# A change to a kernel

A Trainium2 kernel in Tile. Each change is traced through the code before it is run; then its result is given, and at the end why.

## The inputs

From the reference program:

~~~python
kernel_name = 'mk_metaformer_d2_conv_nhwc96_c025c0'
~~~

The reference program's inputs, by name, type and shape:

~~~text
x: float32 [8, 128, 128, 96]
L0_conv_w1: float32 [192, 96]
L0_conv_soa1_scale: float32 [1]
L0_conv_soa1_bias: float32 [1]
L0_conv_cw0: float32 [16, 9, 192, 2]
L0_conv_cw1: float32 [8, 4, 192, 2]
L0_conv_cw2: float32 [24, 13, 192, 2]
L0_conv_sp_w: float32 [48, 96]
L0_conv_bn_gamma: float32 [48]
L0_conv_bn_beta: float32 [48]
L0_conv_bn_mean: float32 [48]
L0_conv_bn_var: float32 [48]
L0_conv_fc1: float32 [36, 144]
L0_conv_mlp_scale: float32 [1]
L0_conv_mlp_bias: float32 [1]
L0_conv_fc2: float32 [576, 36]
L0_conv_w2: float32 [96, 192]
L0_ffn_W1: float32 [384, 96]
L0_ffn_b1: float32 [384]
L0_ffn_W2: float32 [96, 384]
L0_ffn_b2: float32 [96]
L1_conv_W_in: float32 [384, 96]
L1_conv_conv_w: float32 [192, 1, 3, 3]
L1_conv_conv_b: float32 [192]
L1_conv_x_proj_weight: float32 [2, 38, 192]
L1_conv_dt_projs_weight: float32 [2, 192, 6]
L1_conv_dt_projs_bias: float32 [2, 192]
L1_conv_A_logs: float32 [384, 16]
L1_conv_Ds: float32 [384]
L1_conv_W_out: float32 [96, 192]
L1_ffn_W1: float32 [384, 96]
L1_ffn_b1: float32 [384]
L1_ffn_W2: float32 [96, 384]
L1_ffn_b2: float32 [96]
~~~

## The kernel

This version passes the check below. Parts that the changes do not touch are left out, as marked.

~~~python
from contextlib import ExitStack
import concourse.bass as bass
import concourse.tile as tile
from concourse import mybir
from concourse.bass import ds
from concourse.masks import make_identity
from concourse._compat import with_exitstack
F32 = mybir.dt.float32
F16 = mybir.dt.float16
BF16 = mybir.dt.bfloat16
F8 = mybir.dt.float8e5
AF = mybir.ActivationFunctionType
ALU = mybir.AluOpType
PSUM = bass.MemoryType.PSUM
DRAM = bass.MemoryType.DRAM
B, H, W, C = 8, 128, 128, 96
L = H * W
M = 192
NS = 3
CWH = (16, 8, 24)
CWW = (9, 4, 13)
SC, RH = 48, 36
KW = 65
FF = 384
NST = 16
NR = 6
TC = 1024
NCH = L // TC
HB = TC // W
# ... lines 30 to 36 stand in the diff
    v = ap.rearrange("(p o) -> p o", o=1)
    return v if p0 is None else v[p0:p1]
def row(ap, parts):
    n = ap.shape[0]
    return ap.rearrange("(o c) -> o c", o=1).to_broadcast([parts, n])
def layer_norm(nc, pool, x, out, eps, mhalf):
    st = pool.tile([128, TG, 6], F32, tag="ln_st", name="ln_st")
    mv = pool.tile([128, TG, 2], F32, tag="ln_mv", name="ln_mv")
    for j in range(TG):
        nc.vector.bn_stats(st[:, j, :], x[:, j, :])
        nc.vector.bn_aggr(mv[:, j, :], st[:, j, :])
    ve = pool.tile([128, TG], F32, tag="ln_ve", name="ln_ve")
    nc.vector.tensor_scalar(ve, mv[:, :, 1], eps, None, ALU.add)
    rs = pool.tile([128, TG], F32, tag="ln_rs", name="ln_rs")
    nc.gpsimd.tensor_tensor(rs, ve, mhalf, ALU.pow)
    for j in range(TG):
        nc.vector.tensor_scalar(
            out[:, j, :],
            x[:, j, :],
            mv[:, j, 0:1],
            rs[:, j : j + 1],
            ALU.subtract,
            ALU.mult,
            saturate=False,
        )
class Ffn:
    def __init__(self, nc, cpool, lpool, name, w1t, b1, w2t, b2, ident8, mhalf):
        self.nc, self.ident8, self.mhalf = nc, ident8, mhalf
        w1f = lpool.tile([C, FF], F32, name=f"{name}_w1f")
        nc.sync.dma_start(w1f, w1t)
        self.w1 = cpool.tile([C, FF], F8, name=f"{name}_w1")
        nc.vector.tensor_copy(self.w1, w1f, saturate=False)
# ... lines 69 to 79 left out
        nc.sync.dma_start(b2f, row(b2, 128))
        b28 = lpool.tile([128, C], F8, name=f"{name}_b28")
        nc.vector.tensor_copy(b28, b2f, saturate=False)
        self.b2 = cpool.tile([128, 1, C], F32, name=f"{name}_b2")
        nc.vector.tensor_copy(self.b2[:, 0, :], b28)
    def __call__(self, pool, psum, x, out, tags):
# ... lines 86 to 96 left out
        nc.scalar.activation(xt, pt, AF.Copy, saturate=False)
        hq = pool.tile([128, FF // 128, nt], F8, tag="ff_hq", name="ff_hq")
        for k in range(FF // 128):
            ph = psum.tile([128, nt], F32, tag=th, name="ff_ph")
            nc.tensor.matmul(ph, self.w1[:, k * 128 : (k + 1) * 128], xt, start=True, stop=True)
            h1 = pool.tile([128, nt], F16, tag="ff_h1", name="ff_h1")
            nc.scalar.copy(h1, ph)
            h2 = pool.tile([128, nt], F16, tag="ff_h2", name="ff_h2")
            nc.vector.tensor_scalar(h2, h1, self.b1[:, k : k + 1], 0.0, ALU.add, ALU.max)
            nc.vector.tensor_copy(hq[:, k, :], h2, saturate=False)
        py = psum.tile([128, TG, C], F32, tag=ty, name="ff_py")
# ... lines 108 to 117 left out
        nc.scalar.copy(y1, py)
        y2 = pool.tile([128, TG, C], F16, tag="ff_y2", name="ff_y2")
        nc.gpsimd.tensor_tensor(y2, y1, self.b2.to_broadcast([128, TG, C]), ALU.add)
        nc.gpsimd.tensor_tensor(out, x, y2, ALU.add)
def upsample_filters(tc, p, tall):
    nc = tc.nc
    with ExitStack() as ctx:
        one = ctx.enter_context(tc.tile_pool(name="up1", bufs=1))
        two = ctx.enter_context(tc.tile_pool(name="up2", bufs=3))
        psum = ctx.enter_context(tc.tile_pool(name="upp", bufs=4, space=PSUM))
# ... lines 128 to 131 left out
        for s, src in enumerate((p.cw0, p.cw1, p.cw2)):
            nc.sync.dma_start(cw[32 * s : 32 * s + CWW[s], 0 : CWH[s], :], src)
        cwv = cw.rearrange("p h (m c) -> p h m c", c=2)
        G = 3
        for g in range(M // G):
            ps = psum.tile([96, G, 2, KW], F32, tag="up", name="up")
            for i in range(G):
                for c in range(2):
                    for s in range(NS):
                        q = slice(32 * s, 32 * s + CWW[s])
# ... lines 142 to 149 left out
            nc.scalar.copy(t, ps.rearrange("p g c k -> p g (c k)"))
            nc.sync.dma_start(tall[:, g * G : (g + 1) * G, :], t)
def layer0(tc, p, tall, x2d, xcd, zsd):
    nc = tc.nc
    with ExitStack() as ctx:
        cp = ctx.enter_context(tc.tile_pool(name="l0c", bufs=1))
        wk = ctx.enter_context(tc.tile_pool(name="l0w", bufs=2))
        psum = ctx.enter_context(tc.tile_pool(name="l0p", bufs=2, space=PSUM))
        ident = cp.tile([128, 128], F32, name="ident")
        make_identity(nc, ident)
        ident8 = cp.tile([128, 128], F8, name="ident8")
        nc.vector.tensor_copy(ident8, ident, saturate=False)
        mhalf = cp.tile([128, TG], F32, name="mhalf")
        nc.vector.memset(mhalf, -0.5)
        def load(name, src, shape):
            t = cp.tile(shape, F32, name=name)
            nc.sync.dma_start(t, src)
            return t
        cos = load("cos", p.cos, [128, 128])
        sin = load("sin", p.sin, [128, 128])
        fw = load("fw", p.fw, [128, 2 * KW])
        iw = load("iw", p.iw, [128, 128])
        rht = load("rht", p.rht, [96, 128])
        w1 = load("w1", p.w1t, [C, M])
        w2 = load("w2", p.w2t.rearrange("(k p) c -> p k c", p=C), [C, 2, C])
        spw = load("spw", p.spt, [C, SC])
        fc1a = load("fc1a", p.fc1t[0:C, :], [C, RH])
        fc1b = load("fc1b", p.fc1t[C : C + SC, :], [SC, RH])
        fc2 = load("fc2", p.fc2t, [RH, NS * M])
        win = load("win", p.wint, [C, 4 * C])
        s1 = load("s1", row(p.soa1_scale, 128), [128, 1])
        s1b = load("s1b", row(p.soa1_bias, 128), [128, 1])
        ms = load("ms", row(p.mlp_scale, RH), [RH, 1])
        mb = load("mb", row(p.mlp_bias, RH), [RH, 1])
        gam = load("gam", col(p.bn_gamma), [SC, 1])
        bet = load("bet", col(p.bn_beta), [SC, 1])
        bmean = load("bmean", col(p.bn_mean), [SC, 1])
        bvar = load("bvar", col(p.bn_var), [SC, 1])
        bns = cp.tile([SC, 1], F32, name="bns")
        nc.vector.tensor_scalar(bns, bvar, 1e-5, None, ALU.add)
        nc.gpsimd.tensor_tensor(bns, bns, mhalf[:SC, 0:1], ALU.pow)
        nc.vector.tensor_tensor(bns, bns, gam, ALU.mult)
        bnb = cp.tile([SC, 1], F32, name="bnb")
        nc.vector.tensor_tensor(bnb, bmean, bns, ALU.mult)
        nc.vector.tensor_tensor(bnb, bet, bnb, ALU.subtract)
        with tc.tile_pool(name="l0f", bufs=1) as lp:
            ffn = Ffn(nc, cp, lp, "f0", p.f0_w1t, p.f0_b1, p.f0_w2t, p.f0_b2, ident8, mhalf)
        img = cp.tile([128, M, H], F32, name="img")
        gacc = cp.tile([C, NTG], F32, name="gacc")
        sacc = cp.tile([SC, NTG], F32, name="sacc")
        rsel = cp.tile([96, M, 1], F32, name="rsel")
        with tc.For_i(0, B, 1) as b:
            for g in range(NTG):
                xt = wk.tile([128, TG, C], F32, tag="x", name="xt", bufs=3)
                nc.sync.dma_start(
                    xt,
                    p.x[ds(b, 1), g * TG : (g + 1) * TG, :, :].rearrange("o h w c -> w (o h) c"),
# ... lines 207 to 210 left out
                for j in range(TG):
                    nc.tensor.transpose(pt[:, j * 128 : (j + 1) * 128], xn[:, j, :], ident)
                xnt = wk.tile([C, TG * 128], F32, tag="xnt", name="xnt")
                nc.scalar.activation(xnt, pt, AF.Copy, accum_out=gacc[:, g : g + 1])
                pp = psum.tile([SC, TG * 128], F32, tag="p2", name="pp")
                nc.tensor.matmul(pp, spw, xnt, start=True, stop=True)
                sj = wk.tile([SC, TG * 128], F32, tag="sj", name="sj")
                nc.scalar.activation(
                    sj, pp, AF.Relu, bias=bnb, scale=bns, accum_out=sacc[:, g : g + 1]
                )
                for jj in range(TG // 2):
                    px = psum.tile([128, 2, M], F32, tag="p1", name="px")
                    for j in range(2):
                        h = 2 * jj + j
                        nc.tensor.matmul(
                            px[:, j, :], xnt[:, h * 128 : (h + 1) * 128], w1, start=True, stop=True
                        )
                    r = wk.tile([128, 2, M], F32, tag="r", name="r")
                    nc.scalar.activation(r, px, AF.Relu)
                    q = wk.tile([128, 2, M], F32, tag="q", name="q")
                    nc.vector.scalar_tensor_tensor(q, r, s1, r, ALU.mult, ALU.mult)
                    h = g * TG + 2 * jj
                    nc.gpsimd.tensor_scalar(
                        img[:, :, h : h + 2].rearrange("p m h -> p h m"), q, s1b, None, ALU.add
# ... lines 235 to 237 left out
            gm = wk.tile([C, 1], F32, tag="gm", name="gm")
            nc.vector.tensor_scalar(gm, gs, 1.0 / L, None, ALU.mult)
# ... lines 240 to 242 left out
            nc.vector.tensor_scalar(sm, ss, 1.0 / L, None, ALU.mult)
            ph = psum.tile([RH, 1], F32, tag="p0", name="ph")
            nc.tensor.matmul(ph, fc1a, gm, start=True, stop=False)
# ... lines 246 to 249 left out
            nc.vector.scalar_tensor_tensor(h2, hr, ms, hr, ALU.mult, ALU.mult)
            hm = wk.tile([RH, 1], F32, tag="hm", name="hm")
            nc.vector.tensor_tensor(hm, h2, mb, ALU.add)
            hb = wk.tile([RH, 96], F32, tag="hb", name="hb")
            nc.vector.tensor_copy(hb, hm.to_broadcast([RH, 96]))
            lg = wk.tile([96, NS, M], F32, tag="lg", name="lg", bufs=1)
            for s in range(NS):
                pl = psum.tile([96, M], F32, tag="p1", name="pl")
                nc.tensor.matmul(pl, hb, fc2[:, s * M : (s + 1) * M], start=True, stop=True)
                nc.scalar.copy(lg[:, s, :], pl)
            mx = wk.tile([96, M], F32, tag="mx", name="mx", bufs=1)
            nc.vector.tensor_tensor(mx, lg[:, 0, :], lg[:, 1, :], ALU.max)
            nc.vector.tensor_tensor(mx, mx, lg[:, 2, :], ALU.max)
            for s in range(NS):
                nc.vector.tensor_tensor(lg[:, s, :], lg[:, s, :], mx, ALU.subtract)
            nc.scalar.activation(lg, lg, AF.Exp)
            sw = wk.tile([96, M], F32, tag="sw", name="sw", bufs=1)
            nc.vector.tensor_tensor(sw, lg[:, 0, :], lg[:, 1, :], ALU.add)
            nc.vector.tensor_tensor(sw, sw, lg[:, 2, :], ALU.add)
            nc.vector.reciprocal(sw, sw)
            for s in range(NS):
                q = slice(32 * s, 32 * s + 32)
                nc.vector.tensor_tensor(rsel[q, :, 0], lg[q, s, :], sw[q, :], ALU.mult)
            G = 3
            for g in range(M // G):
                m0 = g * G
                tm = wk.tile([96, G, 2 * KW], F32, tag="tm", name="tm", bufs=3)
                nc.sync.dma_start(tm, tall[:, m0 : m0 + G, :])
                tr = wk.tile([96, G, 2 * KW], F32, tag="tr", name="tr")
                nc.gpsimd.tensor_tensor(
                    tr, tm, rsel[:, m0 : m0 + G, :].to_broadcast([96, G, 2 * KW]), ALU.mult
# ... lines 281 to 284 left out
                nc.scalar.copy(cb.rearrange("p g c k -> p g (c k)"), pc)
# ... lines 286 to 289 left out
                nc.scalar.copy(sp[:, :, 0 : 2 * KW], pw)
                nc.vector.tensor_scalar(
                    sp[:, :, 2 * KW : 3 * KW], pw[:, :, 0:KW], -1.0, None, ALU.mult
# ... lines 293 to 298 left out
                nc.vector.tensor_tensor(
                    yr, pf, cb[:, :, 0:1, :].to_broadcast([128, G, 2, KW]), ALU.mult
                )
                yi = wk.tile([128, G, 2, KW], F32, tag="yi", name="yi")
                nc.vector.tensor_tensor(
                    yi, pf, cb[:, :, 1:2, :].to_broadcast([128, G, 2, KW]), ALU.mult
# ... lines 305 to 307 left out
                nc.gpsimd.tensor_tensor(la[:, :, 0:KW], yr[:, :, 0, :], yi[:, :, 1, :], ALU.subtract)
                nc.gpsimd.tensor_tensor(
                    la[:, :, KW:128], yr[:, :, 1, 1 : KW - 1], yi[:, :, 0, 1 : KW - 1], ALU.add
                )
                nc.vector.scalar_tensor_tensor(
                    lb[:, :, 0:KW], yr[:, :, 1, :], -1.0, yi[:, :, 0, :], ALU.mult, ALU.subtract
                )
                nc.scalar.copy(lb[:, :, KW:128], la[:, :, 1 : KW - 1])
# ... lines 316 to 319 left out
                nc.scalar.copy(img[:, m0 : m0 + G, :], pz)
            for g in range(NTG):
                xt = wk.tile([128, TG, C], F32, tag="x", name="xt", bufs=3)
                nc.sync.dma_start(
                    xt,
                    p.x[ds(b, 1), g * TG : (g + 1) * TG, :, :].rearrange("o h w c -> w (o h) c"),
                )
                xs = wk.tile([C, 2, TG * 128], F32, tag="xs", name="xs")
                for k in range(2):
# ... lines 329 to 339 left out
                    else:
                        nc.scalar.copy(xs[:, k, :], ps)
# ... lines 342 to 352 left out
                nc.vector.tensor_tensor(x1, xt, po, ALU.add)
                x2 = wk.tile([128, TG, C], F32, tag="x2", name="x2")
                ffn(wk, psum, x1, x2, ("p1", "p2", "p3"))
                nc.sync.dma_start(
                    x2d[ds(b, 1), g * TG : (g + 1) * TG, :, :].rearrange("o h w c -> w (o h) c"),
# ... lines 358 to 362 left out
                for j in range(TG):
                    nc.tensor.transpose(pt[:, j * 128 : (j + 1) * 128], xn[:, j, :], ident)
                xnt = wk.tile([C, TG * 128], F32, tag="xnt", name="xnt")
                nc.vector.tensor_copy(xnt, pt)
                xz = wk.tile([128, 3, TG, W], F32, tag="xz", name="xz")
                for k in range(3):
                    pi = psum.tile([128, TG, W], F32, tag="p2", name="pi")
# ... lines 370 to 378 left out
                    elif k == 1:
                        nc.vector.tensor_copy(xz[0:64, k], pi[0:64])
                        nc.scalar.activation(xz[64:128, k], pi[64:128], AF.Silu)
                    else:
                        nc.scalar.activation(xz[:, k], pi, AF.Silu)
                r0 = 1 + g * TG
                t0 = g * TG * W
                for src, lo, hi in ((xz[:, 0], 0, 128), (xz[0:64, 1], 128, M)):
                    nc.sync.dma_start(
                        xcd[ds(b, 1), lo:hi, r0 : r0 + TG, :].rearrange("o d h w -> d (o h) w"), src
                    )
                for src, lo, hi in ((xz[64:128, 1], 0, 64), (xz[:, 2], 64, M)):
                    nc.sync.dma_start(
                        zsd[ds(b, 1), lo:hi, t0 : t0 + TG * W].rearrange("o d t -> d (o t)"),
                        src.rearrange("d h w -> d (h w)"),
                    )
def tile_parts(bp, t):
    if t < 2:
        return [(slice(0, 128), 2 * bp + t, slice(0, 128))]
    return [(slice(64 * q, 64 * q + 64), 2 * bp + q, slice(128, M)) for q in range(2)]
def scan_layer(tc, p, xcd, zsd, ud, yfd, gd, dld, bcd):
    nc = tc.nc
    HALF = TC // 2
    NG = NST // 4
    NB = M // 32
    with ExitStack() as ctx:
        cp = ctx.enter_context(tc.tile_pool(name="scc", bufs=1))
        wk = ctx.enter_context(tc.tile_pool(name="scw", bufs=2))
        w1 = ctx.enter_context(tc.tile_pool(name="sc1", bufs=1))
        psa = ctx.enter_context(tc.tile_pool(name="scpa", bufs=2, space=PSUM))
        ps1 = ctx.enter_context(tc.tile_pool(name="scp1", bufs=1, space=PSUM))
        ident = cp.tile([128, 128], F32, name="ident")
        make_identity(nc, ident)
        selx = cp.tile([128, 4, 128], F32, name="selx")
        nc.sync.dma_start(selx, p.selx)
        sely = cp.tile([128, 32], F32, name="sely")
        nc.sync.dma_start(sely, p.sely)
        kinds = (
            [(slice(0, 128), slice(0, 128))],
            [(slice(0, 64), slice(128, M)), (slice(64, 128), slice(128, M))],
        )
        cwt = cp.tile([128, 2, 9], F32, name="cwt")
        cbt = cp.tile([128, 2], F32, name="cbt")
        dtb = cp.tile([128, 2, 2], F32, name="dtb")
        dsk = cp.tile([128, 2, 2], F32, name="dsk")
        for k, parts in enumerate(kinds):
            for q, c in parts:
                nc.sync.dma_start(cwt[q, k, :], p.conv_w[c, :])
                nc.sync.dma_start(cbt[q, k : k + 1], col(p.conv_b, c.start, c.stop))
                for d in range(2):
                    lo, hi = d * M + c.start, d * M + c.stop
                    nc.sync.dma_start(dtb[q, d, k : k + 1], col(p.dt_b, lo, hi))
                    nc.sync.dma_start(dsk[q, d, k : k + 1], col(p.ds, lo, hi))
        at = cp.tile([128, 2, NB, NG], F32, name="at")
        for i in range(4):
            for d in range(2):
                for kb in range(NB):
                    lo = d * M + 32 * kb
                    nc.sync.dma_start(
                        at[32 * i : 32 * i + 32, d, kb, :], p.a_logs[lo : lo + 32, i::4]
                    )
        nc.scalar.activation(at, at, AF.Exp)
        nc.vector.tensor_scalar(at, at, -1.0, None, ALU.mult)
        cdiag = cp.tile([128, 2, 9, 128], F32, name="cdiag")
        ddiag = cp.tile([128, 2, 128], F32, name="ddiag")
        dsum = cp.tile([128, 2], F32, name="dsum")
        nc.vector.tensor_tensor(dsum, dsk[:, 0, :], dsk[:, 1, :], ALU.add)
        for k in range(2):
            for j in range(9):
                nc.vector.tensor_scalar(
                    cdiag[:, k, j, :], ident, cwt[:, k, j : j + 1], None, ALU.mult
                )
            nc.vector.tensor_scalar(ddiag[:, k, :], ident, dsum[:, k : k + 1], None, ALU.mult)
# ... lines 452 to 458 stand in the diff
                for q, b, c in tile_parts(0, t):
                    for lo, n, at0 in (
                        (NR, NST, b * NST),
                        (NR + NST, NST, 2 * NST + b * NST),
# ... lines 463 to 652 stand in the diff
        cp = ctx.enter_context(tc.tile_pool(name="l1c", bufs=1))
        wk = ctx.enter_context(tc.tile_pool(name="l1w", bufs=3))
        psum = ctx.enter_context(tc.tile_pool(name="l1p", bufs=2, space=PSUM))
        ident8 = cp.tile([128, 128], F8, name="ident8")
        mhalf = cp.tile([128, TG], F32, name="mhalf")
        nc.vector.memset(mhalf, -0.5)
        with tc.tile_pool(name="l1f", bufs=1) as lp:
            ident = lp.tile([128, 128], F32, name="ident")
            make_identity(nc, ident)
            nc.vector.tensor_copy(ident8, ident, saturate=False)
            ffn = Ffn(nc, cp, lp, "f1", p.f1_w1t, p.f1_b1, p.f1_w2t, p.f1_b2, ident8, mhalf)
        wo0 = cp.tile([128, C], F32, name="wo0")
        nc.sync.dma_start(wo0, p.woutt[0:128, :])
        wo1 = cp.tile([64, C], F32, name="wo1")
        nc.sync.dma_start(wo1, p.woutt[128:M, :])
        with tc.For_i(0, B, 1) as b:
            for g in range(NTG):
                tok = slice(g * TG * W, (g + 1) * TG * W)
                g0 = wk.tile([128, TG * W], F32, tag="g0", name="g0")
                nc.sync.dma_start(g0, gd[ds(b, 1), 0:128, tok].rearrange("o d t -> d (o t)"))
                g1 = wk.tile([64, TG * W], F32, tag="g1", name="g1")
                nc.sync.dma_start(g1, gd[ds(b, 1), 128:M, tok].rearrange("o d t -> d (o t)"))
                x2 = wk.tile([128, TG, C], F32, tag="x2", name="x2")
                nc.sync.dma_start(
                    x2,
                    x2d[ds(b, 1), g * TG : (g + 1) * TG, :, :].rearrange("o h w c -> w (o h) c"),
                )
                po = psum.tile([128, TG, C], F32, tag="p0", name="po")
                for j in range(TG):
                    js = slice(j * 128, (j + 1) * 128)
                    nc.tensor.matmul(po[:, j, :], g0[:, js], wo0, start=True, stop=False)
                    nc.tensor.matmul(po[:, j, :], g1[:, js], wo1, start=False, stop=True)
                x3 = wk.tile([128, TG, C], F32, tag="x3", name="x3")
                nc.vector.tensor_tensor(x3, x2, po, ALU.add)
                y = wk.tile([128, TG, C], F32, tag="y", name="y")
                ffn(wk, psum, x3, y, ("p1", "p2", "p3"))
                nc.sync.dma_start(
                    out[ds(b, 1), g * TG : (g + 1) * TG, :, :].rearrange("o h w c -> w (o h) c"), y
                )
@with_exitstack
def kernel_body(ctx: ExitStack, tc: tile.TileContext, p: Params, out: bass.AP):
    nc = tc.nc
    dp = ctx.enter_context(tc.tile_pool(name="scratch", bufs=1, space=DRAM))
    tall = dp.tile([96, M, 2 * KW], F32, name="tall")
# ... lines 697 to 707 stand in the diff
        for b in range(B):
            for c in (slice(0, 128), slice(128, M)):
                n = c.stop - c.start
                nc.sync.dma_start(xcd[b, c, 0, :], z[:n, 0:W])
# ... lines 712 to 720 stand in the diff
    layer1_tail(tc, p, x2d, gd, out)
def _cubic(t, a=-0.75):
    t = abs(t)
    if t <= 1.0:
        return (a + 2) * t**3 - (a + 3) * t**2 + 1.0
    if t < 2.0:
        return a * t**3 - 5 * a * t**2 + 8 * a * t - 4 * a
    return 0.0
def _constants():
    import numpy as np
    def resize(old, new):
        r = np.zeros((new, old), np.float32)
        for j in range(new):
            s = j * (old - 1) / (new - 1)
            f = int(np.floor(s))
            for k in range(-1, 3):
                r[j, min(max(f + k, 0), old - 1)] += _cubic(s - (f + k))
        return r
    i = np.arange(128)
    cos = np.cos(2 * np.pi * (np.outer(i, i) % 128) / 128)
    sin = np.sin(2 * np.pi * (np.outer(i, i) % 128) / 128)
    fw = np.concatenate([cos[:, :KW], -sin[:, :KW]], 1) / 128
    k = np.full((KW, 1), 2.0)
    k[0] = k[KW - 1] = 1.0
    iw = np.concatenate([k * cos[:KW], -2 * sin[1 : KW - 1]], 0) / 128
    rht = np.zeros((96, H))
    rwt = np.zeros((96, KW))
    for s in range(NS):
        rht[32 * s : 32 * s + CWH[s]] = resize(CWH[s], H).T
        rwt[32 * s : 32 * s + CWW[s]] = resize(CWW[s], KW).T
    selx = np.zeros((128, 4, 128))
    sely = np.zeros((128, 32))
    for j in range(32):
        for i in range(4):
            sely[32 * i + j, j] = 1
            for r in range(4):
                selx[32 * r + j, r, 32 * i + j] = 1
    made = {"cos": cos, "sin": sin, "fw": fw, "iw": iw, "rht": rht, "rwt": rwt, "selx": selx, "sely": sely}
    return {n: np.ascontiguousarray(a, dtype=np.float32) for n, a in made.items()}
def kernel(**inputs):
# ... lines 761 to 764 left out
    given = {
# ... lines 766 to 787 left out
        "dtt": a["L1_conv_dt_projs_weight"].transpose(0, 2, 1),
        "dt_b": a["L1_conv_dt_projs_bias"].reshape(2 * M),
        "a_logs": a["L1_conv_A_logs"],
        "ds": a["L1_conv_Ds"],
# ... lines 792 to 802 left out
    arrays, p = {}, Params()
    for n, v in given.items():
        v = np.ascontiguousarray(v)
        arrays[f"in_{n}_dram"] = v
        t = nc.dram_tensor(f"in_{n}_dram", v.shape, mybir.dt.from_np(v.dtype), kind="ExternalInput")
        setattr(p, n, t.ap())
    out = nc.dram_tensor("out_0_dram", (B, H, W, C), F32, kind="ExternalOutput").ap()
# ... lines 810 to 813 left out
~~~

## The check

Each version is built for the chip and then run in the instruction-level simulator with its race detector on. The run must end, and the outputs must be finite and agree with the reference within bounds. A version can fail by a data race, a semaphore race, a deadlock, NaN or inf, wrong values, a read of memory that it has not written, or a refusal by the build. The simulator fills memory that was never written with NaN and refuses most reads of bytes that still belong to an earlier tile. Tile gives a tile its slot at its first write; tiles of one tag take their slots in the order in which the code first writes them, while other ready work may be reordered; a deadlock over slots is found when the kernel is built.

## Change 1, to the kernel above

~~~diff
--- before.py
+++ after.py
@@ -30,7 +30,6 @@
 TG = 4
 NTG = H // TG
 XROWS = H + 2 + HB
-UCH = NCH + 2
 class Params:
     pass
 def col(ap, p0=None, p1=None):
@@ -452,7 +451,7 @@
         NX = 4 * NST + 2 * NR
         xpw = cp.tile([128, 2, 3, NX], F32, name="xpw")
         nc.vector.memset(xpw, 0.0)
-        dtw = cp.tile([2 * NR, 2, 3, 128], F32, name="dtw")
+        dtw = cp.tile([NX, 2, 3, 128], F32, name="dtw")
         nc.vector.memset(dtw, 0.0)
         for d in range(2):
             for t in range(3):
@@ -463,190 +462,324 @@
                         (0, NR, 4 * NST + b * NR),
                     ):
                         nc.sync.dma_start(xpw[q, d, t, at0 : at0 + n], p.xpt[d, c, lo : lo + n])
-                    nc.sync.dma_start(dtw[b * NR : (b + 1) * NR, d, t, q], p.dtt[d, :, c])
-        sets = []
-        for s in range(2):
-            k = Params()
-            k.s = s
-            k.u = [cp.tile([128, TC], F32, name=f"u{s}{t}") for t in range(3)]
-            k.du = [cp.tile([128, TC], F32, name=f"du{s}{t}") for t in range(3)]
-            sets.append(k)
-        h0 = cp.tile([128, 12 * NG], F32, name="h0")
+                    lo = 4 * NST + b * NR
+                    nc.sync.dma_start(dtw[lo : lo + NR, d, t, q], p.dtt[d, :, c])
+        h0 = cp.tile([128, 2, 12 * NG], F32, name="h0")
         def halves():
             return [(i, slice(i * HALF, (i + 1) * HALF)) for i in range(2)]
         def kind(t):
             return 0 if t < 2 else 1
-        def prepare(bp, d, k, c):
-            if d == 0:
-                for t in range(3):
+        def conv_steps(plan, bp, c, at0, slots):
+            def load(t, st):
+                def f():
                     xin = wk.tile([128, HB + 2, W + 2], F32, tag="xin", name="xin")
                     nc.gpsimd.memset(xin[:, :, 0:1], 0.0)
                     nc.gpsimd.memset(xin[:, :, W + 1 : W + 2], 0.0)
-                    for q, b, ch in tile_parts(bp, t):
+                    for q, b, ch in tile_parts(0, t):
                         nc.sync.dma_start(
-                            xin[q, :, 1 : W + 1], xcd[b, ch, ds(c * HB, HB + 2), :]
+                            xin[q, :, 1 : W + 1],
+                            xcd[ds(bp * 2 + b, 1), ch, c * HB : c * HB + HB + 2, :].rearrange(
+                                "o d h w -> (o d) h w"
+                            ),
                         )
-                    for i, hs in halves():
-                        pv = ps1.tile([128, HB // 2, W], F32, tag="pp", name="pv")
-                        for j in range(9):
-                            r = i * (HB // 2) + j // 3
-                            nc.tensor.matmul(
-                                pv,
-                                cdiag[:, kind(t), j, :],
-                                xin[:, r : r + HB // 2, j % 3 : j % 3 + W],
-                                start=(j == 0),
-                                stop=(j == 8),
-                            )
-                        nc.scalar.activation(
-                            k.u[t][:, hs],
-                            pv.rearrange("p h w -> p (h w)"),
-                            AF.Identity,
-                            bias=cbt[:, kind(t) : kind(t) + 1],
+                    st["xin"] = xin
+                return f
+            def taps(t, st, i, js):
+                def f():
+                    if js[0] == 0:
+                        st["pv"] = ps1.tile([128, HB // 2, W], F32, tag="pp", name="pv")
+                    for j in js:
+                        r = i * (HB // 2) + j // 3
+                        nc.tensor.matmul(
+                            st["pv"],
+                            cdiag[:, kind(t), j, :],
+                            st["xin"][:, r : r + HB // 2, j % 3 : j % 3 + W],
+                            start=(j == 0),
+                            stop=(j == 8),
                         )
+                return f
+            def evict(t, st, i, hs):
+                def f():
+                    if i == 0:
+                        st["pre"] = wk.tile([128, TC], F32, tag="pre", name="pre")
+                    nc.scalar.activation(
+                        st["pre"][:, hs],
+                        st["pv"].rearrange("p h w -> p (h w)"),
+                        AF.Identity,
+                        bias=cbt[:, kind(t) : kind(t) + 1],
+                    )
+                return f
+            def silu(t, st):
+                def f():
+                    nc.scalar.activation(st["pre"], st["pre"], AF.Silu)
+                    nc.scalar.preload_act_table_set("natural_log_exp_and_others")
+                    nc.sync.dma_start(ud[t, :, c * TC : (c + 1) * TC], st["pre"])
+                return f
+            for t in range(3):
+                st = {}
+                plan(at0 + slots[2 * t] - 4, load(t, st))
+                for i, hs in halves():
+                    at = at0 + slots[2 * t + i]
+                    for n, js in enumerate(((0, 1), (2, 3), (4, 5), (6, 7), (8,))):
+                        plan(at + n, taps(t, st, i, js))
+                    plan(at + 4.4, evict(t, st, i, hs))
+                plan(at0 + slots[2 * t + 1] + 4.6, silu(t, st))
+        def prepare_steps(plan, d, c, k, at0):
+            def load():
+                k.u = []
                 for t in range(3):
-                    nc.scalar.activation(k.u[t], k.u[t], AF.Silu)
-                    nc.sync.dma_start(ud[bp, t, :, ds((c + 1) * TC, TC)], k.u[t])
-            else:
-                for t in range(3):
-                    nc.sync.dma_start(k.u[t], ud[bp, t, :, ds((c + 1) * TC, TC)])
-            dt = w1.tile([2 * NR, TC], F32, tag="dt", name="dt")
-            bc = w1.tile([4 * NST, TC], F32, tag="bc", name="bc")
+                    u = wk.tile([128, TC], F32, tag=f"u{t}", name="u")
+                    nc.sync.dma_start(u, ud[t, :, c * TC : (c + 1) * TC])
+                    k.u.append(u)
+                k.du = [None] * 3
+            def project(i, hs):
+                def f():
+                    if i == 0:
+                        k.bc = w1.tile([NX, TC], F32, tag="bc", name="bc")
+                    px = ps1.tile([NX, HALF], F32, tag="pp", name="px")
+                    for t in range(3):
+                        nc.tensor.matmul(
+                            px, xpw[:, d, t, :], k.u[t][:, hs], start=(t == 0), stop=(t == 2)
+                        )
+                    nc.scalar.copy(k.bc[:, hs], px)
+                return f
+            def store_bc():
+                nc.sync.dma_start(bcd[k.s], k.bc[0 : 4 * NST])
+            def delta(t, st, i, hs):
+                bias = dtb[:, d, kind(t) : kind(t) + 1]
+                def f():
+                    if i == 0:
+                        st["e"] = w1.tile([128, TC], F32, tag="e", name="e")
+                        st["r"] = w1.tile([128, TC], F32, tag="rl", name="rl")
+                    pd = ps1.tile([128, HALF], F32, tag="pp", name="pd")
+                    nc.tensor.matmul(
+                        pd, dtw[4 * NST : NX, d, t, :], k.bc[4 * NST : NX, hs], start=True, stop=True
+                    )
+                    nc.scalar.activation(st["e"][:, hs], pd, AF.Abs, bias=bias)
+                    nc.scalar.activation(st["r"][:, hs], pd, AF.Relu, bias=bias)
+                return f
+            def exp(st):
+                nc.scalar.activation(st["e"], st["e"], AF.Exp, scale=-1.0)
+            def onep(st):
+                st["w"] = w1.tile([128, TC], F32, tag="w", name="w")
+                nc.scalar.activation(st["w"], st["e"], AF.Copy, bias=1.0)
+            def log(st):
+                st["l"] = w1.tile([128, TC], F32, tag="l", name="l")
+                nc.scalar.activation(st["l"], st["w"], AF.Ln)
+            def lost(st):
+                nc.vector.scalar_tensor_tensor(
+                    st["e"], st["w"], -1.0, st["e"], ALU.add, ALU.subtract
+                )
+            def sub(st):
+                nc.gpsimd.tensor_tensor(st["l"], st["l"], st["e"], ALU.subtract)
+            def add(st):
+                nc.gpsimd.tensor_tensor(st["l"], st["l"], st["r"], ALU.add)
+            def store(t, st):
+                nc.sync.dma_start(dld[k.s, t], st["l"])
+            def mul(t, st):
+                k.du[t] = wk.tile([128, TC], F32, tag=f"du{t}", name="du")
+                nc.gpsimd.tensor_tensor(k.du[t], st["l"], k.u[t], ALU.mult)
+            plan(at0, load)
             for i, hs in halves():
-                px = ps1.tile([NX, HALF], F32, tag="pp", name="px")
-                for t in range(3):
-                    nc.tensor.matmul(
-                        px, xpw[:, d, t, :], k.u[t][:, hs], start=(t == 0), stop=(t == 2)
-                    )
-                nc.scalar.copy(bc[:, hs], px[0 : 4 * NST])
-                nc.scalar.copy(dt[:, hs], px[64 : 64 + 2 * NR])
-            nc.sync.dma_start(bcd[k.s], bc)
-            for t in range(3):
-                e = w1.tile([128, TC], F32, tag="e", name="e")
-                r = w1.tile([128, TC], F32, tag="rl", name="rl")
-                bias = dtb[:, d, kind(t) : kind(t) + 1]
+                plan(at0 + 3 + i, project(i, hs))
+            plan(at0 + 5, store_bc)
+            for n, t in enumerate((0, 2, 1)):
+                st = {}
+                at = at0 + 5 + 9 * n
                 for i, hs in halves():
-                    pd = ps1.tile([128, HALF], F32, tag="pp", name="pd")
-                    nc.tensor.matmul(pd, dtw[:, d, t, :], dt[:, hs], start=True, stop=True)
-                    nc.scalar.activation(e[:, hs], pd, AF.Abs, bias=bias)
-                    nc.scalar.activation(r[:, hs], pd, AF.Relu, bias=bias)
-                nc.scalar.activation(e, e, AF.Exp, scale=-1.0)
-                w = w1.tile([128, TC], F32, tag="w", name="w")
-                nc.scalar.activation(w, e, AF.Copy, bias=1.0)
-                l = w1.tile([128, TC], F32, tag="l", name="l")
-                nc.scalar.activation(l, w, AF.Ln)
-                nc.vector.scalar_tensor_tensor(e, w, -1.0, e, ALU.add, ALU.subtract)
-                nc.gpsimd.tensor_tensor(l, l, e, ALU.subtract)
-                nc.gpsimd.tensor_tensor(l, l, r, ALU.add)
-                nc.sync.dma_start(dld[k.s, t], l)
-                nc.gpsimd.tensor_tensor(k.du[t], l, k.u[t], ALU.mult)
-        def scan_pair(bp, d, k, c, t, rr, bt, ct):
-            b, ch = (2 * bp + t, 64 * rr) if t < 2 else (2 * bp + rr, 128)
-            y = ps1.tile([128, HALF], F32, tag="y", name="y")
-            def outer(x):
-                return x[b, ch : ch + 64, ds(c * TC, TC)].rearrange(
-                    "(k d) (h t) -> k h d t", k=2, h=2
-                )
-            if d == 1:
-                yf = wk.tile([128, HALF], F32, tag="yf", name="yf")
-                nc.sync.dma_start(yf, yfd[bp, 2 * t + rr, :, ds(c * HALF, HALF)])
-                zs = wk.tile([128, HALF], F32, tag="zs", name="zs")
-                src = outer(zsd)
-                for k2 in range(2):
-                    for i in range(2):
-                        at0 = 64 * k2 + 32 * i
-                        nc.sync.dma_start(zs[at0 : at0 + 32, :], src[k2, i])
-                nc.tensor.matmul(y, ident, yf, start=True, stop=False)
-            for k2 in range(2):
-                r = 2 * rr + k2
-                kb = r if t < 2 else 4 + k2
-                dlb = wk.tile([128, TC], F32, tag="dlb", name="dlb", bufs=4)
-                nc.sync.dma_start(
-                    dlb,
-                    dld[k.s, t, 32 * r : 32 * r + 32, :]
-                    .rearrange("(o d) t -> o d t", o=1)
-                    .to_broadcast([4, 32, TC]),
-                )
-                dub = ps1.tile([128, TC], F32, tag="dub", name="dub")
-                for i, hs in halves():
-                    nc.tensor.matmul(
-                        dub[:, hs], selx[:, r, :], k.du[t][:, hs], start=True, stop=True
-                    )
-                for j in range(NG):
-                    da = psa.tile([128, TC], F32, tag="da", name="da")
-                    nc.scalar.activation(da, dlb, AF.Exp, scale=at[:, d, kb, j : j + 1])
-                    db = wk.tile([128, TC], F32, tag="db", name="db")
-                    nc.vector.tensor_tensor(db, bt[j], dub, ALU.mult)
-                    h = wk.tile([128, TC], F32, tag="h", name="h", bufs=3)
-                    n = (4 * t + r) * NG + j
-                    init = h0[:, n : n + 1]
-                    if d == 0:
-                        nc.vector.tensor_tensor_scan(h, da, db, init, op0=ALU.mult, op1=ALU.add)
-                        nc.scalar.copy(init, h[:, TC - 1 : TC])
-                    else:
-                        nc.vector.tensor_tensor_scan(
-                            h[:, ::-1], da[:, ::-1], db[:, ::-1], init, op0=ALU.mult, op1=ALU.add
-                        )
-                        nc.scalar.copy(init, h[:, 0:1])
-                    hc = wk.tile([128, TC], F32, tag="hc", name="hc")
-                    nc.gpsimd.tensor_tensor(hc, h, ct[j], ALU.mult)
-                    for i, hs in halves():
-                        q = slice(64 * k2 + 32 * i, 64 * k2 + 32 * i + 32)
-                        nc.tensor.matmul(
-                            y[q, :],
-                            sely,
-                            hc[:, hs],
-                            start=(d == 0 and j == 0),
-                            stop=(d == 0 and j == NG - 1),
-                        )
-                if d == 1:
-                    for i, hs in halves():
-                        q = slice(64 * k2 + 32 * i, 64 * k2 + 32 * i + 32)
-                        nc.tensor.matmul(
-                            y[q, :],
-                            ddiag[:, kind(t), 32 * r : 32 * r + 32],
-                            k.u[t][:, hs],
-                            start=False,
-                            stop=True,
-                        )
-            yo = wk.tile([128, HALF], F32, tag="yo", name="yo")
-            if d == 0:
-                nc.scalar.copy(yo, y)
-                nc.sync.dma_start(yfd[bp, 2 * t + rr, :, ds(c * HALF, HALF)], yo)
-            else:
-                nc.vector.tensor_tensor(yo, zs, y, ALU.mult)
-                dst = outer(gd)
-                for k2 in range(2):
-                    for i in range(2):
-                        at0 = 64 * k2 + 32 * i
-                        nc.sync.dma_start(dst[k2, i], yo[at0 : at0 + 32, :])
-        def scan_batch(bp, d, k, c, b2):
-            bt, ct = [], []
-            for name, at0, out in (("bt", 0, bt), ("ct", 2 * NST, ct)):
-                for j in range(NG):
-                    x = wk.tile([128, TC], F32, tag=name, name=name, bufs=5)
-                    lo = at0 + b2 * NST + 4 * j
+                    plan(at + i, delta(t, st, i, hs))
+                plan(at + 2, lambda st=st: exp(st))
+                plan(at + 3, lambda st=st: onep(st))
+                plan(at + 4, lambda st=st: log(st))
+                plan(at + 4.5, lambda st=st: lost(st))
+                plan(at + 5.5, lambda st=st: sub(st))
+                plan(at + 6.5, lambda st=st: add(st))
+                plan(at + 7.5, lambda t=t, st=st: store(t, st))
+                plan(at + 7.5, lambda t=t, st=st: mul(t, st))
+        def scan_steps(plan, bp, d, c, k, at0):
+            bt, ct = {}, {}
+            def load_bc(b2, what, j):
+                base, out = (0, bt) if what == "bt" else (2 * NST, ct)
+                def f():
+                    x = wk.tile([128, TC], F32, tag=what, name=what, bufs=5)
+                    lo = base + b2 * NST + 4 * j
                     nc.sync.dma_start(
                         x,
                         bcd[k.s, lo : lo + 4, :]
                         .rearrange("i (o t) -> i o t", o=1)
                         .to_broadcast([4, 32, TC]),
                     )
-                    out.append(x)
-            for t, rr in ((b2, 0), (b2, 1), (2, b2)):
-                scan_pair(bp, d, k, c, t, rr, bt, ct)
-        for bp in range(B // 2):
-            for d in range(2):
-                nc.vector.memset(h0, 0.0)
-                prepare(bp, d, sets[0], 0 if d == 0 else NCH - 1)
-                with tc.For_i(0, NCH // 2, 1) as it:
-                    for s in range(2):
-                        if d == 0:
-                            c, nxt = it * 2 + s, it * 2 + (s + 1)
-                        else:
-                            c, nxt = it * -2 + (NCH - 1 - s), it * -2 + (NCH - 2 - s)
-                        scan_batch(bp, d, sets[s], c, 0)
-                        prepare(bp, d, sets[1 - s], nxt)
-                        scan_batch(bp, d, sets[s], c, 1)
+                    out[b2, j] = x
+                return f
+            def load_delta(blk):
+                t, r = blk["t"], blk["r"]
+                def f():
+                    blk["dl"] = wk.tile([128, TC], F32, tag="dlb", name="dlb", bufs=3)
+                    nc.sync.dma_start(
+                        blk["dl"],
+                        dld[k.s, t, 32 * r : 32 * r + 32, :]
+                        .rearrange("(o d) t -> o d t", o=1)
+                        .to_broadcast([4, 32, TC]),
+                    )
+                return f
+            def spread(blk):
+                def f():
+                    blk["du"] = ps1.tile([128, TC], F32, tag="dub", name="dub")
+                    for i, hs in halves():
+                        nc.tensor.matmul(
+                            blk["du"][:, hs],
+                            selx[:, blk["r"], :],
+                            k.du[blk["t"]][:, hs],
+                            start=True,
+                            stop=True,
+                        )
+                return f
+            def decay(blk, j, un):
+                def f():
+                    un["da"] = psa.tile([128, TC], F32, tag="da", name="da")
+                    nc.scalar.activation(
+                        un["da"], blk["dl"], AF.Exp, scale=at[:, d, blk["kb"], j : j + 1]
+                    )
+                return f
+            def inject(blk, j, un):
+                def f():
+                    un["db"] = wk.tile([128, TC], F32, tag="db", name="db")
+                    nc.vector.tensor_tensor(un["db"], bt[blk["b2"], j], blk["du"], ALU.mult)
+                return f
+            def scan(blk, j, un):
+                n = (4 * blk["t"] + blk["r"]) * NG + j
+                un["init"] = h0[:, d, n : n + 1]
+                def f():
+                    h = un["h"] = wk.tile([128, TC], F32, tag="h", name="h", bufs=3)
+                    da, db = un["da"], un["db"]
+                    if d == 1:
+                        h, da, db = h[:, ::-1], da[:, ::-1], db[:, ::-1]
+                    nc.vector.tensor_tensor_scan(
+                        h, da, db, un["init"], op0=ALU.mult, op1=ALU.add
+                    )
+                return f
+            def keep(un):
+                def f():
+                    last = TC - 1 if d == 0 else 0
+                    nc.scalar.copy(un["init"], un["h"][:, last : last + 1])
+                return f
+            def read(blk, j, un):
+                def f():
+                    un["hc"] = wk.tile([128, TC], F32, tag="hc", name="hc", bufs=3)
+                    nc.gpsimd.tensor_tensor(un["hc"], un["h"], ct[blk["b2"], j], ALU.mult)
+                return f
+            def total(blk, j, un, pr):
+                def f():
+                    y = pr["y"]
+                    for i, hs in halves():
+                        q = slice(64 * blk["k2"] + 32 * i, 64 * blk["k2"] + 32 * i + 32)
+                        nc.tensor.matmul(
+                            y[q, :],
+                            sely,
+                            un["hc"][:, hs],
+                            start=(d == 0 and j == 0),
+                            stop=(d == 0 and j == NG - 1),
+                        )
+                    if d == 1 and j == NG - 1:
+                        r = blk["r"]
+                        for i, hs in halves():
+                            q = slice(64 * blk["k2"] + 32 * i, 64 * blk["k2"] + 32 * i + 32)
+                            nc.tensor.matmul(
+                                y[q, :],
+                                ddiag[:, kind(blk["t"]), 32 * r : 32 * r + 32],
+                                k.u[blk["t"]][:, hs],
+                                start=False,
+                                stop=True,
+                            )
+                return f
+            def outer(x, pr):
+                return x[ds(bp * 2 + pr["b2"], 1), pr["ch"] : pr["ch"] + 64, c * TC : (c + 1) * TC].rearrange(
+                    "o (k d) (h t) -> k h (o d) t", k=2, h=2
+                )
+            def load_pair(pr):
+                def f():
+                    if d == 1:
+                        pr["yf"] = wk.tile([128, HALF], F32, tag="yf", name="yf")
+                        nc.sync.dma_start(pr["yf"], yfd[pr["m"], :, c * HALF : (c + 1) * HALF])
+                        pr["zs"] = wk.tile([128, HALF], F32, tag="zs", name="zs")
+                        src = outer(zsd, pr)
+                        for n in range(4):
+                            nc.sync.dma_start(
+                                pr["zs"][32 * n : 32 * n + 32, :], src[n // 2, n % 2]
+                            )
+                return f
+            def open_pair(pr):
+                def f():
+                    pr["y"] = ps1.tile([128, HALF], F32, tag="y", name="y")
+                    if d == 1:
+                        nc.tensor.matmul(pr["y"], ident, pr["yf"], start=True, stop=False)
+                return f
+            def close_pair(pr):
+                def f():
+                    yo = wk.tile([128, HALF], F32, tag="yo", name="yo")
+                    if d == 0:
+                        nc.scalar.copy(yo, pr["y"])
+                        nc.sync.dma_start(yfd[pr["m"], :, c * HALF : (c + 1) * HALF], yo)
+                    else:
+                        nc.vector.tensor_tensor(yo, pr["zs"], pr["y"], ALU.mult)
+                        dst = outer(gd, pr)
+                        for n in range(4):
+                            nc.sync.dma_start(dst[n // 2, n % 2], yo[32 * n : 32 * n + 32, :])
+                return f
+            pairs = [(b2, t, rr) for b2 in range(2) for t, rr in ((b2, 0), (b2, 1), (2, b2))]
+            for m, (b2, t, rr) in enumerate(pairs):
+                gm = at0 + 8 * m
+                pr = {"b2": b2, "ch": 64 * rr if t < 2 else 128, "m": m}
+                if m % 3 == 0:
+                    for j in range(NG):
+                        plan(gm - 5 + j, load_bc(b2, "bt", j))
+                        plan(gm - 4 + j, load_bc(b2, "ct", j))
+                plan(gm - 6, load_pair(pr))
+                plan(gm + 1.9, open_pair(pr))
+                for k2 in range(2):
+                    gb = gm + 4 * k2
+                    r = 2 * rr + k2
+                    blk = {"t": t, "r": r, "k2": k2, "b2": b2, "kb": r if t < 2 else 4 + k2}
+                    plan(gb - 7, load_delta(blk))
+                    plan(gb - 1.5, spread(blk))
+                    units = [{} for _ in range(NG)]
+                    for j, un in enumerate(units):
+                        g = gb + j
+                        plan(g - 1, decay(blk, j, un))
+                        plan(g + 1 - 0.05, keep(un))
+                        plan(g + 1, read(blk, j, un))
+                        plan(g + 2, total(blk, j, un, pr))
+                    for at1, f, j in (
+                        (0.00, inject, 0),
+                        (0.01, inject, 1),
+                        (0.02, scan, 0),
+                        (1.00, inject, 2),
+                        (1.01, scan, 1),
+                        (2.00, inject, 3),
+                        (2.01, scan, 2),
+                        (3.00, scan, 3),
+                    ):
+                        plan(gb + at1, f(blk, j, units[j]))
+                plan(gm + 9.1, close_pair(pr))
+        jobs = [(0, c) for c in range(NCH)] + [(1, c) for c in reversed(range(NCH))]
+        UN = 12 * NG
+        SLOTS = (12.2, 21.2, 30.2, 35.2, 40.2, 45.2)
+        with tc.For_i(0, B // 2, 1) as bp:
+            with tc.manual_schedule():
+                steps = []
+                def plan(at, f):
+                    steps.append((at, len(steps), f))
+                plan(-300, lambda: nc.vector.memset(h0, 0.0))
+                for n, (d, c) in enumerate(jobs):
+                    k = Params()
+                    k.s = n % 4
+                    at0 = UN * n
+                    scan_steps(plan, bp, d, c, k, at0)
+                    prepare_steps(plan, d, c, k, at0 - UN + 5)
+                    if d == 0:
+                        conv_steps(plan, bp, c, at0 - 2 * UN, SLOTS)
+                for _, _, f in sorted(steps, key=lambda x: x[:2]):
+                    f()
 def layer1_tail(tc, p, x2d, gd, out):
     nc = tc.nc
     with ExitStack() as ctx:
@@ -697,11 +830,11 @@
     x2d = dp.tile([B, H, W, C], F32, name="x2d")
     xcd = dp.tile([B, M, XROWS, W], F32, name="xcd")
     zsd = dp.tile([B, M, L], F32, name="zsd")
-    ud = dp.tile([B // 2, 3, 128, UCH * TC], F32, name="ud")
-    yfd = dp.tile([B // 2, 6, 128, L // 2], F32, name="yfd")
+    ud = dp.tile([3, 128, L], F32, name="ud")
+    yfd = dp.tile([6, 128, L // 2], F32, name="yfd")
     gd = dp.tile([B, M, L], F32, name="gd")
-    dld = dp.tile([2, 3, 128, TC], F32, name="dld")
-    bcd = dp.tile([2, 4 * NST, TC], F32, name="bcd")
+    dld = dp.tile([4, 3, 128, TC], F32, name="dld")
+    bcd = dp.tile([4, 4 * NST, TC], F32, name="bcd")
     with tc.tile_pool(name="zero", bufs=1) as zp:
         z = zp.tile([128, (HB + 1) * W], F32, name="z")
         nc.vector.memset(z, 0.0)
@@ -712,9 +845,6 @@
                 nc.sync.dma_start(
                     xcd[b, c, H + 1 : XROWS, :], z[:n, :].rearrange("p (h w) -> p h w", w=W)
                 )
-        for bp in range(B // 2):
-            for t in range(3):
-                nc.sync.dma_start(ud[bp, t, :, 0:TC], z[:, 0:TC])
     upsample_filters(tc, p, tall)
     layer0(tc, p, tall, x2d, xcd, zsd)
     scan_layer(tc, p, xcd, zsd, ud, yfd, gd, dld, bcd)
~~~

### Trace

1. Hunks in order.
 - `UCH` goes.
 - `dtw` grows from 12 to `NX` = 76 partitions, with rows filled at `4 * NST + b * NR`.
 - The resident `u`/`du` sets go; tags `u0..2` and `du0..2` in `wk` replace them.
 - `h0` gains a direction axis.
 - `prepare`, `scan_pair` and `scan_batch` become closures placed on a time line by `plan`, sorted and called inside `tc.manual_schedule()` in a dynamic loop over `bp`. Tags: xin, pre, pp, bc, e, rl, w, l, bt, ct, dlb, dub, da, db, h, hc, y, yf, zs, yo.
 - DRAM: `ud` and `yfd` lose the batch-pair axis; `dld` and `bcd` get four slots. The zero fill of `ud` goes.

2. Does anything still use the padding or `UCH`? `ud` is now `[3, 128, L]`, indexed `c * TC : (c + 1) * TC` with c from 0 to 15, ending at 16384 = L. The old prefetch one chunk past the end is gone, so the padding has no reader. `xcd` rows for c = 15 are 120 to 129, below `XROWS` = 138.

3. Space. Per-partition bytes in `cp`: 512 + 2048 + 128 + 72 + 8 + 16 + 16 + 192 + 9216 + 1024 + 8 + 1824 + 3072 + 384 = 18520.
 In `wk`: u and du 49152, xin 10400, pre 8192, bt and ct 40960, dlb 12288, db 8192, h 12288, hc 12288, and yf, zs, yo together 12288, giving 166048.
 `w1` holds bc, e, rl, w, l: 20480.
 The sum is 205048 against about 212992 usable (the Trainium skill's SBUF page gives about 208 KiB), so nearly 8 KB remain.
 PSUM: da 2×2 banks, dub 2, pp 1, y 1, exactly 8.

4. `dtw` and `bc` at partition 64. `dtw[4 * NST : NX, d, t, :]` and `k.bc[4 * NST : NX, hs]` both start at 64 with 12 rows, a legal row tile start. `xpw` places the dt columns at 64 + 6b, so px rows 64 to 75 are dt, and `nc.scalar.copy(k.bc[:, hs], px)` moves all 76 rows unshifted. `dtw` rows 64 to 75 are memset and then filled; the other batch's rows stay zero. Can this row tile collide in the pp bank with full-height matmuls? Each pp tile is read by ScalarE before the slot passes on, so two writers are separated by that read.

5. Name capture. `decay` uses `at[:, d, blk["kb"], ...]`, the A tile. Does any `at = ...` shadow it? `conv_steps` and `prepare_steps` assign a local `at`; `scan_steps` assigns only `at0` and `at1`, and `plan`'s parameter is local. `decay` therefore sees the tile. Late binding: lambdas bind `st=st`, `t=t`; factories take arguments; `k` is fresh per job and passed as a parameter. `w1.tile` in `onep` still names the pool.

6. Program order now decides slots: a new tile whose first write precedes an old tile's last access could block for ever. Times are taken modulo 48 (`UN` = 12·4).
 pp, one slot: pv holds [12.2, 16.6], [21.2, 25.6], [30.2, 34.6], [35.2, 39.6], [40.2, 44.6], [45.2, 49.6], the last reaching 1.6 of the next turn. `prepare_steps` starts at 5: px at 8 and 9, pd at 10, 11, 19, 20, 28, 29, each begun and consumed within one closure. None falls inside a pv span.

7. Conv tiles. xin, two slots: loads at 8.2, 26.2, 36.2, last taps at 25.2, 39.2, 49.2. The load at 36.2 follows 25.2; the next job's 56.2 follows 39.2. pre spans 16.6–25.8, 34.6–39.8, 44.6–49.8, which do not overlap.

8. bt, five slots. First-half loads at -5 to -2, second-half loads at 19, 20, 21, 22. The load at 19 takes the fifth slot. The one at 20 needs bt[0,0], last read by `inject` at 20.00 (m = 2, k2 = 1, gb = 20). This is a tie; `key=lambda x: x[:2]` breaks it by index, and m = 2 was planned before m = 3, so the read comes first. Loads at 21 and 22 follow reads at 20.01 and 21.00. The next job's load at 44 ties with an inject at 44.00 of the earlier job, again lower in index.
 ct: loads at 20 to 23, reads of the old tiles at 21 to 24; ties at 21, 22 and 23 resolve the same way.

9. Block tiles.
 - dlb, three slots: load at gb-7, last decay at gb+2; the third later load is at gb+5.
 - dub, one slot: last inject gb+2.00, next spread gb+2.5.
 - da, two: decays at gb-1, gb, gb+1, gb+2; scans at .02, 1.01, 2.01, 3.00. The decay at gb+1 follows scan 0, gb+2 follows scan 1, gb+3 follows scan 2, gb+4 follows scan 3.
 - db, two: inject 2 at 1.00 after scan 0; inject 3 at 2.00 after scan 1; the next block's at 4.00 and 4.01 after scans 2 and 3.
 - h: written by scan, finished by the read at gb+j+1; hc lives one unit. Both have three slots.
 - y, one: opened at gm+1.9, last total at gm+9, closed at 9.1, next opened at 9.9.
 - zs: load of pair m+2 at gm+10, use at 9.1; yf is freed earlier.

10. Job-length tiles. u for job n loads at 48n-43; its last reader is the `ddiag` matmul in `total` at 48n+49, and job n+2 loads at 48n+53. du is last read by spread at 42.5, and n+2 first writes it beyond 48n+65. bc: first write at 8, last pd at 29. e, rl, w, l repeat every 9 units, and the latest use is at +7.5 for l, whose next write is at +13.

11. Producers before consumers. ud for job n is stored by 48n-46.2 and loaded at 48n-43. dld t = 0, 2, 1 is stored at 48n-30.5, -21.5, -12.5, the first read at 48n-7. bcd is stored at 48n-38, read from 48n-5. yfd c = 15 is written at 720+8m+9.1 and read at 768+8m-6. Index m follows the same `pairs` list in both directions. The memset of `h0` at -300 precedes everything and covers both directions.

12. Values. In d = 0, each quadrant's first matmul has `start` at j = 0. In d = 1, the identity matmul starts all four quadrants and the rest accumulate, ending with `ddiag`. `keep` takes column TC-1 or 0 by direction before the next chunk's scan. In `pairs` the batch is b2 for all three entries, matching `ch` and `kb`. `outer` maps n to (n//2, n%2), that is 64·k2 + 32·i. The size-1 `o` merges with d as in the untouched layers.

13. Across `bp`, ud, yfd, dld and bcd are reused. The loop is a plain `For_i`, whose back edge drains and runs an all-engine barrier, so old readers finish first. Operands: `tensor_tensor_scan` and `inject` each take one PSUM tensor, GpSimd touches SBUF only, and VectorE's wide inputs all start at partition 0.

14. Open points: the builder's treatment of `manual_schedule` and of `preload_act_table_set("natural_log_exp_and_others")`. The set name exists in the Trainium skill's ScalarE page; the skill does not say how `preload_act_table_set` works, and no printed line shows a fault.

15. Weighing: no certain fault was found. The riskiest new access is the single pp slot shared by conv taps spread over several steps and by px/pd; `SLOTS = (12.2, 21.2, 30.2, 35.2, 40.2, 45.2)` closes it. Next are the bt/ct ties, closed by the sort key. The forecast is a pass, with a slot deadlock or a build refusal as the remaining risk.

Verdict before the run: it passes the check (chance of passing: 81 in 100).

### Result

The version passed the check. It also gave the right result on a Trainium2 chip.

## Why change 1 passed

A near version deadlocked:

~~~text
DeadlockException: Deadlock detected!
Tile px_10127 (needed by I-10128, InstMatmult from kernel.py::541) is waiting for a slot of tag 'pp' of pool 'scp1' (bufs=1); all of that tag's slots are held by pv_10110.
If the tiles on a line above must be live at the same time, raise bufs= for their tag or give some of them another tag.
  line 939, in kernel: with tile.TileContext(nc) as tc:
~~~

From that version to this one:

~~~diff
--- before.py
+++ after.py
@@ -470,5 +470,5 @@
         def kind(t):
             return 0 if t < 2 else 1
-        def conv_steps(plan, bp, c, at0, gap):
+        def conv_steps(plan, bp, c, at0, slots):
             def load(t, st):
                 def f():
@@ -518,11 +518,11 @@
             for t in range(3):
                 st = {}
-                at = at0 + 16 * gap * t
-                plan(at - 4 * gap, load(t, st))
+                plan(at0 + slots[2 * t] - 4, load(t, st))
                 for i, hs in halves():
+                    at = at0 + slots[2 * t + i]
                     for n, js in enumerate(((0, 1), (2, 3), (4, 5), (6, 7), (8,))):
-                        plan(at + gap * (7 * i + n), taps(t, st, i, js))
-                    plan(at + gap * (7 * i + 5.5), evict(t, st, i, hs))
-                plan(at + gap * 14, silu(t, st))
+                        plan(at + n, taps(t, st, i, js))
+                    plan(at + 4.4, evict(t, st, i, hs))
+                plan(at0 + slots[2 * t + 1] + 4.6, silu(t, st))
         def prepare_steps(plan, d, c, k, at0):
             def load():
@@ -764,4 +764,5 @@
         jobs = [(0, c) for c in range(NCH)] + [(1, c) for c in reversed(range(NCH))]
         UN = 12 * NG
+        SLOTS = (12.2, 21.2, 30.2, 35.2, 40.2, 45.2)
         with tc.For_i(0, B // 2, 1) as bp:
             with tc.manual_schedule():
@@ -777,5 +778,5 @@
                     prepare_steps(plan, d, c, k, at0 - UN + 5)
                     if d == 0:
-                        conv_steps(plan, bp, c, at0 - 2 * UN + 4, 0.95)
+                        conv_steps(plan, bp, c, at0 - 2 * UN, SLOTS)
                 for _, _, f in sorted(steps, key=lambda x: x[:2]):
                     f()
~~~

The easiest place to break was tag `pp` in `scp1`, opened with `bufs=1`. Convolution `pv`, projection `px` and delta `pd` all use that single slot, in the order sorted under `tc.manual_schedule()`. A `pv` stays live from its first tap to `evict`, several steps later, so no other `pp` tile may first be written in between.

`SLOTS = (12.2, 21.2, 30.2, 35.2, 40.2, 45.2)`, with taps at `at + n` and the eviction at `at + 4.4`, keeps this right. Modulo 48 the spans are 12.2–16.6, 21.2–25.6, 30.2–34.6, 35.2–39.6, 40.2–44.6 and 45.2–49.6. `px` falls at 8 and 9, `pd` at 10, 11, 19, 20, 28 and 29, and each is read within its own closure.

The near version used offset 4 and `gap` 0.95. Its first `pv` ran from 4 to 4 + 0.95·5.5 = 9.225, across `px` at 8. The message names exactly that pair: `px_10127` waits for a slot held by `pv_10110`. All nine taps were already placed by 7.8. Likely the cycle closes on ScalarE: the `pv` eviction comes after the `px` copy, which needs the `px` matmul, which needs the slot.

The one-slot rule comes from the code and the message.

The trace in hindsight. The forecast was right. Step 6 decided it: it listed all six `pv` spans and all eight `px`/`pd` times modulo 48 and found no overlap, exactly the condition the near version broke. No step that bears on the verdict is false; only step 12's comparison is loose, since the printed lines of the untouched layers merge the size-1 `o` with h or t, not with d. The recount agrees for step 3's 205048 bytes, step 7's spans, step 8's ties, step 9's slot turns and the store and load times of steps 10 and 11. The builder doubts of step 14, `manual_schedule` and `preload_act_table_set`, rested on unseen behaviour; the accepted build and the right result on a chip settle them for this version.

To carry over. When a change interleaves pipelines by a hand-made time line, list for every shared tag the first write and last access of each tile modulo the job period, and check that no more tiles than `bufs` are live at once, including tiles spread over several steps and the order of equal times.
